# A change to a kernel

A Trainium2 kernel in raw Bass. Each change is traced through the code before it is run; then its result is given, and at the end why.

## The inputs

From the reference program:

~~~python
kernel_name = 'mk_flamingo_gated_d1_seqx_r8_79acd5'
~~~

The reference program's inputs, by name, type and shape:

~~~text
x: float32 [2, 512, 128]
ctx_1024: float32 [2, 154, 128]
g_xattn: float32 [1]
g_ffn: float32 [1]
L0_xattn_Wq: float32 [128, 128]
L0_xattn_Wk: float32 [128, 128]
L0_xattn_Wv: float32 [128, 128]
L0_xattn_Wo: float32 [128, 128]
L0_ffn_Wr: float32 [128, 8]
L0_ffn_W1: float32 [8, 128, 512]
L0_ffn_b1: float32 [8, 512]
L0_ffn_W2: float32 [8, 512, 128]
L0_ffn_b2: float32 [8, 128]
~~~

## The kernel

This version passes the check below. Parts that the changes do not touch are left out, as marked.

~~~python
from contextlib import ExitStack
import concourse.bass as bass
from concourse import mybir
F32 = mybir.dt.float32
F32R = mybir.dt.float32r
BF16 = mybir.dt.bfloat16
F16 = mybir.dt.float16
U32 = mybir.dt.uint32
ALU = mybir.AluOpType
ACT = mybir.ActivationFunctionType
AX = mybir.AxisListType
P = 128
B, S, D = 2, 512, 128
C = 154
H, HD = 16, 8
T = B * S
NT = T // P
QT = S // P
C1 = C - P
CP = P + 32
Q1 = S - P
E, F = 8, 512
FC = F // P
TOPK = 2
CAP = max(1, int(T * 1.25 / E))
SLOTS = TOPK * CAP
ST = -(-SLOTS // P)
LAST = SLOTS - (ST - 1) * P
ROW = 132
SCALE = float(HD) ** -0.5
NEG = -1e30
EPS = 1e-5
FAR = 8192.0
OW = HD + 1
NG = 4 * B
VW = 32
SPLIT_FIRST = 4
PRODUCTS = ((0, 0), (0, 1), (1, 0))
PARTS = 3
def groups_of_heads(qt):
    if qt == 0:
        return [(4 * n, 4, P) for n in range(4)]
    return [(0, 3, C), (3, 3, C), (6, 3, C), (9, 3, C), (12, 2, C), (14, 2, C)]
def build(nc, x, ctxT, gx, gf, wqT, wkT, wvT, woT, wr, w1, b1T, w2, b2T, out):
    with ExitStack() as stack:
        def sb(name, shape, dt=F32):
            return stack.enter_context(nc.sbuf_tensor(name, shape, dt))
        def psum(name, shape, dt=F32):
            return stack.enter_context(nc.psum_tensor(name, shape, dt))
        def sem(name):
            return stack.enter_context(nc.semaphore(name))
        slots = nc.dram_tensor("slots", (E * SLOTS, ROW), F32, kind="Internal").ap()
        results = nc.dram_tensor("results", (TOPK * T, D), F32, kind="Internal").ap()
        X = sb("X", [P, NT, D])
        CT = sb("CT", [P, B, P + 4 * 32])
        WQ, WK, WV, WO = (sb(n, [P, D]) for n in ("WQ", "WK", "WV", "WO"))
        WR = sb("WR", [P, E])
# ... lines 58 to 61 left out
        G = sb("G", [P, 2])
# ... lines 63 to 69 left out
        minus_one = sb("minus_one", [P, 1])
        pack_q = sb("pack_q", [P, 2, 4, 4, 4, HD], F32R)
        mask_q = sb("mask_q", [P, 4, P], BF16)
        mask_k0 = sb("mask_k0", [P, P], BF16)
# ... lines 74 to 99 left out
        k1 = shared[:, B * H * C:B * H * C + B * 4 * P].rearrange("p (b i j k) -> p b i j k", b=B, i=4, j=4)
        vs = sb("vs", [P, 2 * B, H, PARTS, HD], BF16)
        v0 = sb("v0", [P, B, H, VW], BF16)
        v1 = sb("v1", [P, B, 4, 4, VW], BF16)
        top = sb("top", [P, B, QT, H])
        top2 = sb("top2", [P, QT, H, 4 * HD], BF16)
        p0_all = sb("p0_all", [P, 2 * 4 * S])
        p0 = p0_all[:, :].rearrange("p (t j q) -> p t j q", t=2, j=4)
# ... lines 108 to 116 left out
        inv = sb("inv", [P, NG, QT, 4])
        attn = sb("attn", [P, QT, 4, 4, HD])
        attnT = CT[:, :, :].rearrange("p b k -> p (b k)")
        gate = sb("gate", [P, 2])
# ... lines 121 to 140 left out
        w1_part = w1_all[:, :].rearrange("p (e w f) -> p e w f", e=E, w=2)
        w2_low = sb("w2_low", [P, SPLIT_FIRST, 2, FC, D], F32R)
        w2_high = q_pack_all[:, 0:(E - SPLIT_FIRST) * 2 * FC * D].rearrange(
            "p (e w c d) -> p e w c d", e=E - SPLIT_FIRST, w=2, c=FC)
        def w1_whole(e):
            return W1[:, e % 2] if e < SPLIT_FIRST else w_late[:, e - SPLIT_FIRST, 0]
        def w2_whole(e):
            return W2[:, e % 2] if e < SPLIT_FIRST else w_late[:, e - SPLIT_FIRST, 1].rearrange(
                "p (c d) -> p c d", c=FC)
        def w2_part(e):
            return w2_low[:, e] if e < SPLIT_FIRST else w2_high[:, e - SPLIT_FIRST]
        y = p1[:, :, :].rearrange("p t (n d) -> p t n d", d=D)
        gelu_first = sb("gelu_first", [P, 1])
        yT = sb("yT", [P, 2, ST * P])
        result_of = sb("result_of", [P, E, ST], U32)
        yk = xn_all[:, :].rearrange("p (n k d) -> p n k d", k=TOPK, n=NT)
        fin = X
        sc = psum("sc", [P, 4, 512])
        sc1 = psum("sc1", [P, 512])
        av = psum("av", [P, 512])
        turn = [psum(f"turn{n}", [P, 512]) for n in range(2)]
        x_in = [sem(f"x_in{b}") for b in range(B)]
        ctx_in, ctx_rep, wk_in, wv_in, wq_in, wo_in, small_in = (
            sem(n) for n in ("ctx_in", "ctx_rep", "wk_in", "wv_in", "wq_in", "wo_in", "small_in"))
        w_in = [sem(f"w_in{e}") for e in range(E)]
        pool_step = sem("pool_step")
        zero_ready = sem("zero_ready")
        consts1, consts2, consts3 = sem("consts1"), sem("consts2"), sem("consts3")
        laid = sem("laid")
        vec_step = sem("vec_step")
        var_ready, rstd_ready, xn_ready = sem("var_ready"), sem("rstd_ready"), sem("xn_ready")
        kv_ps, kT_ready, v_copied, v_ready = (sem(n) for n in ("kv_ps", "kT_ready", "v_copied", "v_ready"))
        minus_ready, k_packed_ps, k_packed = sem("minus_ready"), sem("k_packed_ps"), sem("k_packed")
        q_packed_ps, q_packed = sem("q_packed_ps"), sem("q_packed")
        kT_split, kTr_first, kTr_ready, k_ready = sem("kT_split"), sem("kTr_first"), sem("kTr_ready"), sem("k_ready")
        xnT_ps, xnT_ready, q_ps, q_high, q_ready = (
            sem(n) for n in ("xnT_ps", "xnT_ready", "q_ps", "q_high", "q_ready"))
        turn_full, turn_free = sem("turn_full"), sem("turn_free")
        top_ready, pack_raw_ready, pack_ready = sem("top_ready"), sem("pack_raw_ready"), sem("pack_ready")
        sc_full, sc_free, pv_done = sem("sc_full"), sem("sc_free"), sem("pv_done")
        p_low, p1_low = sem("p_low"), sem("p1_low")
        oT_ready = sem("oT_ready")
        w_high, w_split, w_late_split = sem("w_high"), sem("w_split"), sem("w_late_split")
        fold_made = sem("fold_made")
        cleared, v_part, v_left = sem("cleared"), sem("v_part"), sem("v_left")
        gate_ready = sem("gate_ready")
        rows_ready = sem("rows_ready")
        onehot_ready, slot_ready = sem("onehot_ready"), sem("slot_ready")
        diff_ready, ediff_ready = sem("diff_ready"), sem("ediff_ready")
        sent = sem("sent")
        xs_in = [sem(f"xs_in{e}") for e in range(E)]
        xsT_high = sem("xsT_high")
        xsT_ps, xsT_ready = sem("xsT_ps"), sem("xsT_ready")
        h_ps, h_ready, h_split = sem("h_ps"), sem("h_ready"), sem("h_split")
        yT_ps, yT_ready, y_ps, y_ready = sem("yT_ps"), sem("yT_ready"), sem("y_ps"), sem("y_ready")
        back = [sem(f"back{n}") for n in range(2)]
        padded, result_rows = sem("padded"), sem("result_rows")
        yk_in = [sem(f"yk_in{n}") for n in range(4)]
        weights_ready, second_ready = sem("weights_ready"), sem("second_ready")
        fin_ready, stored = sem("fin_ready"), sem("stored")
        x_d = x.rearrange("(n p) d -> p n d", p=P)
        out_d = out.rearrange("(n p) d -> p n d", p=P)
        res_d = results.rearrange("(n p k) d -> p n (k d)", p=P, k=TOPK)
        blocks = ((0, QT), (QT, QT + 2), (QT + 2, NT))
        LATER = [(1, 0), (2, 0), (1, 1), (2, 1), (1, 2), (2, 2), (1, 3), (1, 4), (2, 3), (2, 4)]
        NPIECES = 4
        BESIDE = [(6, 0, 1), (7, 0, 2), (8, 0, 3)]
        BEHIND = [(5, 0, 0), (8, 0, 4)]
        maxima_todo = [(b, qt, *h) for b in range(B) for i in range(4) for qt in range(QT)
                       for h in groups_of_heads(qt) if h[0] // 4 == i]
        shares = (7, 4, 6, 6, 6, 5, 5, 5)
        maxima_first = maxima_todo[:shares[0]]
        FIRST_HEADS = 6
        def maxima_beside(g, n):
            todo = maxima_todo[sum(shares[:g + 1]):sum(shares[:g + 2])]
            cut = (0, 1, 2, 3, None)
            return todo[cut[n]:cut[n + 1]]
        turns = shares[0] * ["maximum"] + [("pack", 0)]
        for g in range(NG + 2):
            turns += ["maximum" for n in range(3) for _ in maxima_beside(g, n)]
            turns += [("fold", g - 2)] if g >= 2 else []
            turns += ["maximum" for _ in maxima_beside(g, 3)]
            turns += ["after" for when, _, _ in BESIDE if when == g]
            turns += [("pack", g + 1)] if g + 1 < NG else []
            turns += ["after" for when, _, _ in BEHIND if when == g]
        def fold_use(g):
            return sum(t[0] != "pack" for t in turns[:turns.index(("fold", g)) + 1])
        block = stack.enter_context(nc.Block())
        @block.sync
        def _(sp):
            sp.dma_start(X[:, 0:QT, :], x_d[:, 0:QT, :]).then_inc(x_in[0], 16)
            sp.dma_start(CT[:, :, 0:C], ctxT[:, :, 0:C]).then_inc(ctx_in, 16)
            sp.dma_start(CT[:, :, C:CP], ctxT[:, :, 0:CP - C]).then_inc(ctx_in, 16)
            sp.dma_start(X[:, QT:NT, :], x_d[:, QT:NT, :]).then_inc(x_in[1], 16)
            sp.dma_start(WV[:, :], wvT).then_inc(wv_in, 16)
            sp.wait_ge(zero_ready, 1)
            sp.dma_start(slots.rearrange("(p n) r -> p n r", p=P),
                         slot0[:, :].unsqueeze(1).to_broadcast([P, E * SLOTS // P, ROW])).then_inc(laid, 16)
            sp.dma_start(results.rearrange("(p n) d -> p n d", p=P),
                         zeros[:, :].unsqueeze(1).to_broadcast([P, TOPK * T // P, D])).then_inc(laid, 16)
            sp.dma_start(G[:, 0:1], gx.partition_broadcast(P)).then_inc(small_in, 16)
            sp.dma_start(G[:, 1:2], gf.partition_broadcast(P)).then_inc(small_in, 16)
            sp.dma_start(WR[:, :], wr).then_inc(small_in, 16)
            sp.dma_start(B1[:, :, :], b1T).then_inc(small_in, 16)
            sp.dma_start(WO[:, :], woT).then_inc(wo_in, 16)
            sp.dma_start(B2[:, :], b2T).then_inc(wo_in, 16)
            for e in range(E):
                if 2 <= e < SPLIT_FIRST:
                    sp.wait_ge(w_split, e - 1)
                if e == SPLIT_FIRST:
                    sp.wait_ge(p_low, 2 * NG)
                sp.dma_start(w1_whole(e), w1[e]).then_inc(w_in[e], 16)
                sp.dma_start(w2_whole(e), w2[e].rearrange("(c p) d -> p c d", p=P)).then_inc(w_in[e], 16)
            sp.wait_ge(sent, 16 * NT * TOPK)
            for e in range(E):
                full = slots[e * SLOTS:e * SLOTS + (ST - 1) * P, :].rearrange("(n p) r -> p n r", p=P)
                sp.dma_start(xs[:, e, 0:ST - 1, :], full).then_inc(xs_in[e], 16)
                sp.dma_start(xs[0:LAST, e, ST - 1, :],
                             slots[e * SLOTS + (ST - 1) * P:(e + 1) * SLOTS, :]).then_inc(xs_in[e], 16)
            for n in range(2):
                sp.wait_ge(back[n], 16 * E // 2 * ST)
            n = NT // NPIECES
            for c in range(NPIECES):
                sp.dma_start(yk[:, n * c:n * c + n].rearrange("p n k d -> p n (k d)"),
                             res_d[:, n * c:n * c + n, :]).then_inc(yk_in[c], 16)
            for c in range(NPIECES):
                sp.wait_ge(fin_ready, c + 1)
                sp.dma_start(out_d[:, n * c:n * c + n, :], fin[:, n * c:n * c + n, :]).then_inc(stored, 16)
            sp.wait_ge(stored, 16 * NPIECES)
        @block.gpsimd
        def _(pool):
            steps = [0]
            def step(ins):
                steps[0] += 1
                ins.then_inc(pool_step, 1)
                pool.wait_ge(pool_step, steps[0])
# ... lines 277 to 284 left out
            step(pool.affine_select(out=head_mask[:, :, :], in_=head_mask[:, :, :], compare_op=ALU.is_ge,
                                    fill=0.0, base=0, pattern=[[-HD, 4], [-32, 4]], channel_multiplier=1))
            pool.affine_select(out=head_mask[:, :, :], in_=head_mask[:, :, :], compare_op=ALU.is_ge,
                               fill=0.0, base=HD - 1, pattern=[[HD, 4], [32, 4]],
                               channel_multiplier=-1).then_inc(consts1, 1)
            step(pool.memset(minus_raw[:, :, :], 0.0))
            step(pool.affine_select(out=minus_raw[:, :, :], in_=minus_raw[:, :, :], compare_op=ALU.not_equal,
                                    fill=-1.0, base=-3 * HD, pattern=[[-32, 4], [-1, 2]],
                                    channel_multiplier=1))
            def packing(dst, part_of):
                for pair, part in enumerate(part_of):
                    m = dst[:, part, :, :, pair, :]
                    last = pool.affine_select(out=m, in_=m, compare_op=ALU.not_equal, fill=1.0, base=0,
                                              pattern=[[-HD, 4], [-32, 4], [-1, HD]], channel_multiplier=1)
                return last
            def root(tiles, n):
                pool.wait_ge(var_ready, n)
                nc.gpsimd.tensor_tensor(rstd[:, slice(*tiles)], mean_var[:, slice(*tiles), 1],
                                        half[:, slice(*tiles)], ALU.pow).then_inc(rstd_ready, 1)
# ... lines 304 to 316 left out
            pool.wait_ge(cleared, 2)
            step(pool.memset(v0[:, :, :, PARTS * HD:PARTS * HD + 1], 1.0))
            for j in range(4):
                step(pool.memset(v1[32 * j:32 * j + C1, :, :, j, PARTS * HD:PARTS * HD + 1], 1.0))
            step(pool.memset(block_mask[:, :], 1.0))
            step(pool.affine_select(out=block_mask[:, :], in_=block_mask[:, :], compare_op=ALU.is_ge,
# ... lines 323 to 325 left out
            def keys_for_max(b, h0):
                pool.tensor_tensor(kTr[:, b, h0:H],
                                   kT_part[:, 0, b, 0:C].unsqueeze(1).to_broadcast([P, H - h0, C]),
                                   head_mask[:, :, :].rearrange("p i j -> p (i j)")[:, h0:H].unsqueeze(2)
                                   .to_broadcast([P, H - h0, C]), ALU.mult).then_inc(kTr_ready, 1)
# ... lines 331 to 342 left out
            for b in range(B):
                pool.wait_ge(v_part, b + 1)
                pool.tensor_tensor(v_rest[:, b].rearrange("p b (h d) -> p b h d", h=H),
                                   v_rest[:, 1 - b].rearrange("p b (h d) -> p b h d", h=H),
                                   vs[:, :, :, b, :], ALU.subtract).then_inc(v_left, 1)
                pool.tensor_tensor(k1[:, b], k_pack[:, :, b, P:CP].unsqueeze(2).to_broadcast([P, 4, 4, 32]),
                                   block_mask[:, :].unsqueeze(1).unsqueeze(3).to_broadcast([P, 4, 4, 32]),
                                   ALU.mult).then_inc(k_ready, 1)
            step(pool.memset(fold[:, :, :], 0.0))
            for part in range(PARTS + 1):
                cols = fold[:, :, 0:HD] if part < PARTS else fold[:, :, HD:OW]
                step(pool.affine_select(out=cols, in_=cols, compare_op=ALU.not_equal, fill=1.0,
                                        base=-HD * part, pattern=[[-32, 4], [-1, HD if part < PARTS else 1]],
                                        channel_multiplier=1))
            pool.memset(upto[:, :], 1.0).then_inc(fold_made, 1)
# ... lines 358 to 371 left out
            def split_weights(n):
                e = n // 2
                pool.wait_ge(w_in[e], 32)
                w, part = ((w1_whole(e), w1_part[:, e]), (w2_whole(e), w2_part(e)))[n % 2]
                step(pool.tensor_copy(part[:, 0], w))
                last = pool.tensor_tensor(part[:, 1], w, part[:, 0], ALU.subtract)
                if n % 2:
                    last.then_inc(w_split, 1)
# ... lines 380 to 413 left out
        def _(act):
            act.dma_start(WK[:, :], wkT).then_inc(wk_in, 16)
            act.dma_start(WQ[:, :], wqT).then_inc(wq_in, 16)
            act.wait_ge(kv_ps, 1)
            act.activation(kT[:, :, :], sc1[:, 0:B * CP], ACT.Copy).then_inc(kT_ready, 1)
            def turned_rows(b):
                act.wait_ge(xnT_ps, b + 1)
                act.activation(xnT[:, b, :], sc[:, b, :], ACT.Copy).then_inc(xnT_ready, 1)
            def high_queries(b):
                act.wait_ge(q_ps, b + 1)
                act.activation(qT[:, 0, b, :], sc[:, 2 + b, :], ACT.Copy).then_inc(q_high, 1)
            def packing(n):
                act.wait_ge(pack_raw_ready, n + 1)
                act.activation((pack_k, pack_q)[n][:, :, :, :, :, :], pack_raw[:, n], ACT.Copy).then_inc(pack_ready, 1)
            turned_rows(0)
            packing(0)
            high_queries(0)
            act.wait_ge(minus_ready, 1)
            for i in range(4):
                act.wait_ge(k_packed_ps, i + 1)
                act.activation(k_pack[:, i], (sc1, av)[i % 2][:, 0:B * CP].rearrange("p (b k) -> p b k", b=B),
                               ACT.Identity, bias=minus_one[:, :]).then_inc(k_packed, 1)
            def split_values(part):
                if part:
                    act.wait_ge(v_left, part)
                else:
                    act.wait_ge(v_copied, 1)
                act.activation(vs[:, :, :, part, :],
                               v_rest[:, (part + 1) % 2].rearrange("p b (h d) -> p b h d", h=H),
                               ACT.Copy).then_inc(v_part, 1)
            turned_rows(1)
            packing(1)
            act.wait_ge(kv_ps, 2)
            act.activation(v_rest[:, 1].rearrange("p b d -> p (b d)"), av[:, :],
                           ACT.Copy).then_inc(v_copied, 1)
            split_values(0)
            high_queries(1)
            def pack(g):
                act.wait_ge(q_packed_ps, g + 1)
                act.activation(q_pack[:, g % 4, g // 4, :], turn[turns.index(("pack", g)) % 2][:, :],
                               ACT.Copy).then_inc(q_packed, 1)
            act.wait_ge(k_packed, 4)
            pack(0)
            split_values(1)
            act.wait_ge(small_in, 64)
            act.activation(gate[:, :], G[:, :], ACT.Tanh).then_inc(gate_ready, 1)
            def high_weights(e):
                act.wait_ge(w_in[e], 32)
                act.activation(w1_part[:, e, 0], w1_whole(e), ACT.Copy)
                act.activation(w2_part(e)[:, 0], w2_whole(e), ACT.Copy).then_inc(w_high, 1)
            def copy_values(g):
                act.wait_ge(pv_done, g + 1)
                if g >= 2:
                    act.wait_ge(turn_full, fold_use(g - 2))
                act.activation(oT[:, g % 2, :], av[:, :], ACT.Copy).then_inc(oT_ready, 1)
            for g in range(NG):
                t = g % 2
                if g >= 2:
                    act.wait_ge(p_low, 2 * g - 2)
                    act.wait_ge(p1_low, g - 1)
                    act.wait_ge(pv_done, g - 1)
                for pair in range(2):
                    heads = slice(2 * pair, 2 * pair + 2)
                    act.wait_ge(sc_full, 3 * g + pair + 1)
                    act.activation(p0[:, t, heads, :], sc[:, heads, :], ACT.Exp, scale=SCALE)
                    act.activation(p0_part[:, t, 0, heads, :], sc[:, heads, :], ACT.Exp,
                                   scale=SCALE).then_inc(sc_free, 1)
                if g + 1 < NG:
                    pack(g + 1)
                if g >= 1:
                    copy_values(g - 1)
                act.wait_ge(sc_full, 3 * g + 3)
                act.activation(p1[:, t, :], sc1[:, 0:Q1], ACT.Exp, scale=SCALE)
                act.activation(p1_part[:, t, 0, :], sc1[:, 0:Q1], ACT.Exp, scale=SCALE).then_inc(sc_free, 1)
                if g == 0:
                    split_values(2)
            copy_values(NG - 1)
            for e in range(SPLIT_FIRST, E):
                high_weights(e)
            for k, (t0, t1) in enumerate(blocks):
                act.wait_ge(diff_ready, k + 1)
                act.activation(ediff[:, t0:t1], diff[:, t0:t1], ACT.Exp).then_inc(ediff_ready, 1)
            def high_rows(e):
                act.wait_ge(xsT_ps, e + 1)
                if e >= 2:
                    act.wait_ge(h_ps, FC * (e - 1))
                act.activation(xsT[:, e % 2, 0, :], turn[e % 2][:, 0:SLOTS], ACT.Copy).then_inc(xsT_high, 1)
            def add_bias(e):
                act.wait_ge(yT_ps, e + 1)
                if e >= 2:
                    act.wait_ge(y_ps, e - 1)
                act.activation(yT[:, e % 2, 0:SLOTS], (sc1, av)[e % 2][:, 0:SLOTS], ACT.Identity,
                               bias=B2[:, e:e + 1]).then_inc(yT_ready, 1)
            act.activation(gelu_first[:, :], G[:, 0:1], ACT.Gelu)
            act.wait_ge(wo_in, 32)
            high_rows(0)
            for e in range(E):
                if e + 1 < E:
                    high_rows(e + 1)
                if e >= 2:
                    act.wait_ge(h_split, 2 * e - 2)
                else:
                    act.wait_ge(w_late_split, E - SPLIT_FIRST)
                for c in range(FC):
                    act.wait_ge(h_ps, FC * e + c + 1)
                    act.activation(hT[:, e % 2, c, :], sc[:, c, 0:SLOTS], ACT.Gelu,
                                   bias=B1[:, e, c:c + 1]).then_inc(h_ready, 1)
                if e:
                    add_bias(e - 1)
            add_bias(E - 1)
            n = NT // NPIECES
            act.wait_ge(weights_ready, 1)
            for c in range(NPIECES):
                act.wait_ge(yk_in[c], 16)
                for t in range(n * c, n * c + n):
                    last = act.activation(yk[:, t, 1, :], yk[:, t, 1, :], ACT.Copy, scale=weight[:, t, 1:2])
                last.then_inc(second_ready, 1)
        @block.tensor
        def _(pe):
            uses, full = [0], [0]
            occupied = [None, None]
            def bank(reader=None):
                n = uses[0] % 2
                uses[0] += 1
                if occupied[n]:
                    pe.wait_ge(*occupied[n])
                if reader is None:
                    full[0] += 1
                    reader = (turn_free, full[0])
                occupied[n] = reader
                return turn[n]
            pe.wait_ge(ctx_in, 32)
            pe.wait_ge(wk_in, 16)
            pe.matmul(sc1[:, 0:B * CP], WK[:, :], CT[:, :, 0:CP], start=True, stop=True).then_inc(kv_ps, 1)
            def queries(b):
                pe.wait_ge(xnT_ready, b + 1)
                pe.matmul(sc[:, 2 + b, :], WQ[:, :], xnT[:, b, :], start=True, stop=True).then_inc(q_ps, 1)
            def turn_rows(b):
                pe.wait_ge(xn_ready, b + 1)
                for t in range(QT):
                    mm = pe.transpose(sc[:, b, t * P:t * P + P], xn[:, QT * b + t, :], identf[:, :])
                mm.then_inc(xnT_ps, 1)
            pe.wait_ge(wq_in, 16)
# ... lines 557 to 584 left out
            def pack_dims(b, i, ps):
                for part in range(2):
                    pe.matmul(ps, pack_q[:, part, i].rearrange("p j s d -> p (j s d)"), qT[:, part, b, :],
                              start=(part == 0), stop=False, skip_group_check=True)
            def pack_maxima(i, ps):
                for t in range(QT):
                    mm = pe.matmul(ps[:, t * P:t * P + P],
                                   top2[:, t, 4 * i:4 * i + 4, :].rearrange("p j s -> p (j s)"), identb[:, :],
                                   start=False, stop=True, skip_group_check=True)
                return mm
            def scores(g, pair):
                b, i = divmod(g, 4)
                pe.wait_ge(q_packed, g + 1)
                if g:
                    pe.wait_ge(sc_free, 3 * g - 2 + pair)
                for j in (2 * pair, 2 * pair + 1):
                    q = slice(32 * j, 32 * j + 32)
                    pe.matmul(sc[:, j, :], k_pack[q, i, b, 0:P], q_pack[q, i, b, :], start=True, stop=False,
                              skip_group_check=True)
                    mm = pe.matmul(sc[:, j, 0:P], identb[:, :], mask_k0[:, :], start=False, stop=True,
                                   skip_group_check=True)
                mm.then_inc(sc_full, 1)
            def last_scores(g):
                b, i = divmod(g, 4)
                if g:
                    pe.wait_ge(sc_free, 3 * g)
                pe.matmul(sc1[:, 0:Q1], k1[:, b, i].rearrange("p j k -> p (j k)"), q_pack[:, i, b, P:S],
                          start=True, stop=False, skip_group_check=True)
                pe.matmul(sc1[:, 0:32], identb[:, :], mask_k1[:, :], start=False, stop=True,
                          skip_group_check=True).then_inc(sc_full, 1)
            def values(g):
# ... lines 616 to 618 left out
                for part in range(2):
# ... lines 620 to 623 left out
                    for j in range(4):
                        pe.matmul(av[32 * j:32 * j + VW, :], v0[:, b, 4 * j + i, :],
                                  p0_part[:, g % 2, part, j, :], start=(part == 0), stop=False,
                                  skip_group_check=True)
# ... lines 628 to 633 left out
            def fold_parts(g):
                pe.wait_ge(oT_ready, g + 1)
                pe.wait_ge(fold_made, 1)
                ps = bank()
                w = 4 * OW
                for t in range(QT):
                    mm = pe.matmul(ps[:, t * w:t * w + w], oT[:, g % 2, t * P:t * P + P],
                                   fold[:, :, :].rearrange("p j d -> p (j d)"), start=(t == 0), stop=True,
                                   skip_group_check=True)
                mm.then_inc(turn_full, 1)
                use_of["fold", g] = full[0]
# ... lines 645 to 686 left out
            def pack(g):
                b, i = divmod(g, 4)
                ps = bank((q_packed, g + 1))
                pack_dims(b, i, ps[:, :])
                pe.wait_ge(top_ready, g + 1)
                pack_maxima(i, ps).then_inc(q_packed_ps, 1)
            def project_values():
                pe.wait_ge(wv_in, 16)
                pe.wait_ge(ctx_rep, B)
                pe.wait_ge(k_packed, 4)
                for b in range(B):
                    pe.matmul(av[:, b * D:b * D + D], CT[:, b, 0:P], WV[:, :], start=(b == 0), stop=True,
                              skip_group_check=True)
                for b in range(B):
                    mm = pe.matmul(av[:, (B + b) * D:(B + b) * D + D], CT[:, b, P:P + 128], WV[:, :],
                                   start=False, stop=True, skip_group_check=True)
                mm.then_inc(kv_ps, 1)
# ... lines 704 to 714 left out
            pe.wait_ge(k_ready, 1)
            pe.wait_ge(consts3, 1)
            pe.wait_ge(q_ready, 2)
            for g in range(NG + 2):
                if g == 0:
                    pe.wait_ge(kTr_ready, 1)
                if g == 2:
                    pe.wait_ge(kTr_ready, 2)
                maxima(maxima_beside(g, 0))
                if g < NG:
                    scores(g, 0)
                maxima(maxima_beside(g, 1))
                if g < NG:
                    scores(g, 1)
                maxima(maxima_beside(g, 2))
                if g < NG:
                    last_scores(g)
                if g >= 2:
                    fold_parts(g - 2)
                maxima(maxima_beside(g, 3))
                for when, k, n in BESIDE:
                    if when == g:
                        post(k, n)
                if g == 1:
                    pe.wait_ge(v_ready, 5 * B)
                if 1 <= g <= NG:
                    values(g - 1)
                if g + 1 < NG:
                    pack(g + 1)
                if g == 3:
                    pe.wait_ge(k_ready, 2)
                for when, k, n in BEHIND:
                    if when == g:
                        post(k, n)
            for k, n in LATER:
                post(k, n)
            def gather(e):
                ps = turn[e % 2]
                pe.wait_ge(xs_in[e], 32)
                if e == 0:
                    pe.wait_ge(turn_free, full[0])
                if e > 1:
                    pe.wait_ge(xsT_ready, e - 1)
                for n in range(ST):
                    m = P if n < ST - 1 else LAST
                    mm = pe.transpose(ps[:, n * P:n * P + m], xs[0:m, e, n, 0:D], identf[0:m, 0:m])
                mm.then_inc(xsT_ps, 1)
            def up(e):
                if e < SPLIT_FIRST:
                    pe.wait_ge(w_split, e + 1)
                else:
                    pe.wait_ge(w_late_split, e - SPLIT_FIRST + 1)
                pe.wait_ge(xsT_ready, e + 1)
                if e == 0:
                    pe.wait_ge(sc_free, 3 * NG)
                for c in range(FC):
                    if e:
                        pe.wait_ge(h_ready, FC * (e - 1) + c + 1)
                    for wp, xp in PRODUCTS:
                        mm = pe.matmul(sc[:, c, 0:SLOTS], w1_part[:, e, wp, c * P:c * P + P],
                                       xsT[:, e % 2, xp, :], start=(wp == xp == 0), stop=(wp == 1))
                    mm.then_inc(h_ps, 1)
            def down(e):
                ps = (sc1, av)[e % 2][:, 0:SLOTS]
                if e >= 2:
                    pe.wait_ge(y_ready, e - 1)
                pe.wait_ge(h_split, 2 * e + 2)
                for c in range(FC):
                    for wp, hp in PRODUCTS:
                        mm = pe.matmul(ps, w2_part(e)[:, wp, c, :], hT_part[:, e % 2, hp, c, :],
                                       start=(c == 0 and wp == hp == 0), stop=(c == FC - 1 and wp == 1))
                mm.then_inc(yT_ps, 1)
            def turn_results(e):
                pe.wait_ge(yT_ready, e + 1)
                pe.wait_ge(padded, 1)
                for n in range(ST):
                    mm = pe.transpose((sc1, av)[e % 2][:, n * P:n * P + P], yT[:, e % 2, n * P:n * P + P],
                                      identf[:, :])
                mm.then_inc(y_ps, 1)
            gather(0)
            for e in range(E):
                if e + 1 < E:
                    gather(e + 1)
                up(e)
                if e >= 2:
                    turn_results(e - 2)
                if e:
                    down(e - 1)
            turn_results(E - 2)
            down(E - 1)
            turn_results(E - 1)
        @block.vector
        def _(dve):
            steps, uses, banks, norms = [0], [0], [0], [0]
            def step(ins):
                steps[0] += 1
                ins.then_inc(vec_step, 1)
                dve.wait_ge(vec_step, steps[0])
            def bank():
                uses[0] += 1
                dve.wait_ge(turn_full, uses[0])
                banks[0] += 1
                return turn[(banks[0] - 1) % 2]
            def pass_bank():
                banks[0] += 1
            def statistics(tiles, src):
                for t in range(*tiles):
                    last = dve.bn_stats(stats[:, t, :], src[:, t, :])
                step(last)
                for t in range(*tiles):
                    last = dve.bn_aggr(mean_var[:, t, :], stats[:, t, :])
                step(last)
                v = mean_var[:, slice(*tiles), 1]
                dve.tensor_scalar(v, v, EPS, None, ALU.add).then_inc(var_ready, 1)
            def layernorm(tiles, src, dst, ready):
                norms[0] += 1
                dve.wait_ge(rstd_ready, norms[0])
                for t in range(*tiles):
                    last = dve.tensor_scalar(dst[:, t, 0:D], src[:, t, :], mean_var[:, t, 0:1],
                                             rstd[:, t:t + 1], ALU.subtract, ALU.mult)
                last.then_inc(ready, 1)
            def maxima(todo):
                for b, qt, h0, nh, keys in todo:
                    ps = bank()
                    dve.tensor_reduce(top[:, b, qt, h0:h0 + nh],
                                      ps[:, 0:nh * keys].rearrange("p (h k) -> p h k", h=nh),
                                      AX.X, ALU.max).then_inc(turn_free, 1)
            def split_maxima(g):
                b, i = divmod(g, 4)
                dve.wait_ge(turn_free, uses[0])
                heads = slice(4 * i, 4 * i + 4)
                step(dve.tensor_copy(top2[:, :, heads, 3 * HD], top[:, b, :, heads]))
                dve.tensor_tensor(top2[:, :, heads, 3 * HD + 1], top[:, b, :, heads],
                                  top2[:, :, heads, 3 * HD], ALU.subtract).then_inc(top_ready, 1)
            def low_parts(g):
                t = g % 2
                if g >= 2:
                    dve.wait_ge(pv_done, g - 1)
                for pair in range(2):
                    dve.wait_ge(sc_free, 3 * g + pair + 1)
                    heads = slice(2 * pair, 2 * pair + 2)
                    dve.tensor_tensor(p0_part[:, t, 1, heads], p0[:, t, heads], p0_part[:, t, 0, heads],
                                      ALU.subtract).then_inc(p_low, 1)
            def normalise(g):
                ps = bank()[:, 0:QT * 4 * OW].rearrange("p (t j d) -> p t j d", t=QT, j=4)
                step(dve.reciprocal(inv[:, g], ps[:, :, :, HD]))
                dve.tensor_tensor(attn[:, :, g % 4], ps[:, :, :, 0:HD],
                                  inv[:, g].unsqueeze(3).to_broadcast([P, QT, 4, HD]),
                                  ALU.mult).then_inc(turn_free, 1)
            def copy_turned(dst, k):
                t0, t1 = blocks[k]
                ps = bank()
                dve.tensor_copy(dst[:, t0 % QT * P:t0 % QT * P + (t1 - t0) * P],
                                ps[:, 0:(t1 - t0) * P]).then_inc(turn_free, 1)
            def residual(k):
                tiles = slice(*blocks[k])
                ps = bank()
                dve.wait_ge(gate_ready, 1)
                dve.scalar_tensor_tensor(x1[:, tiles, :].rearrange("p t d -> p (t d)"),
                                         ps[:, 0:(tiles.stop - tiles.start) * D], gate[:, 0:1],
                                         X[:, tiles, :].rearrange("p t d -> p (t d)"),
                                         ALU.mult, ALU.add).then_inc(turn_free, 1)
                dve.wait_ge(turn_free, uses[0])
                statistics(blocks[k], x1)
            def choose(k):
                t0, t1 = blocks[k]
                n = t1 - t0
                cols = slice(TOPK * t0, TOPK * t1)
                ps = bank()
                dve.tensor_copy(logits[:, t0:t1, :].rearrange("p t e -> p (t e)"),
                                ps[:, 0:n * E]).then_inc(turn_free, 1)
                dve.wait_ge(turn_free, uses[0])
                for t in range(t0, t1):
                    last = dve.max(best[:, t, :], logits[:, t, :])
                step(last)
                for t in range(t0, t1):
                    last = dve.max_index(best_at[:, t, :], best[:, t, :], logits[:, t, :])
                step(last)
                step(dve.tensor_copy(chosen[:, t0:t1, :], best_at[:, t0:t1, 0:TOPK]))
                dve.wait_ge(consts3, 2)
                oh = onehot[:, t0:t1].rearrange("p t k e -> p (t k) e")
                dve.tensor_tensor(oh, expert_no[:, :].unsqueeze(1).to_broadcast([P, n * TOPK, E]),
                                  chosen[:, t0:t1, :].rearrange("p t k -> p (t k)").unsqueeze(2)
                                  .to_broadcast([P, n * TOPK, E]), ALU.is_equal).then_inc(onehot_ready, 1)
                dve.tensor_tensor(diff[:, t0:t1], best[:, t0:t1, 1], best[:, t0:t1, 0],
                                  ALU.subtract).then_inc(diff_ready, 1)
                dve.wait_ge(onehot_ready, k + 1)
                step(dve.tensor_tensor(picked[:, cols, :].rearrange("p (t k) e -> p t (k e)", k=TOPK),
                                       oh.rearrange("p (t k) e -> p t (k e)", k=TOPK),
                                       base[:, :, :].rearrange("p k e -> p (k e)").unsqueeze(1)
                                       .to_broadcast([P, n, TOPK * E]), ALU.mult))
                step(dve.tensor_reduce(first[:, cols], picked[:, cols, :], AX.X, ALU.add))
            def place(k):
                t0, t1 = blocks[k]
                cols = slice(TOPK * t0, TOPK * t1)
                ps = bank()
                dve.tensor_tensor(picked[:, cols, :],
                                  ps[:, 0:(t1 - t0) * TOPK * E].rearrange("p (c e) -> p c e", e=E),
                                  onehot[:, t0:t1].rearrange("p t k e -> p (t k) e"),
                                  ALU.mult).then_inc(turn_free, 1)
                dve.wait_ge(turn_free, uses[0])
                step(dve.tensor_reduce(rank[:, cols], picked[:, cols, :], AX.X, ALU.add))
                dve.tensor_scalar(over[:, cols], rank[:, cols], float(CAP), FAR, ALU.is_gt, ALU.mult)
                step(dve.tensor_tensor(first[:, cols], first[:, cols], rank[:, cols], ALU.add))
                dve.tensor_tensor(slot_of[:, cols], first[:, cols], over[:, cols],
                                  ALU.add).then_inc(slot_ready, 1)
            dve.memset(pack_raw[:, :, :, :, :, :, :], 0.0).then_inc(cleared, 1)
            dve.wait_ge(x_in[0], 16)
            statistics((0, QT), X)
            dve.memset(v0[:, :, :, :], 0.0)
            dve.memset(v1[:, :, :, :, :], 0.0).then_inc(cleared, 1)
            layernorm((0, QT), X, xn, xn_ready)
            dve.wait_ge(consts2, 1)
            dve.tensor_reduce(minus_one[:, :], minus_raw[:, :, :], AX.XY, ALU.add).then_inc(minus_ready, 1)
            dve.wait_ge(kT_ready, 1)
            step(dve.tensor_copy(kT_part[:, 0], kT[:, :, :]))
            dve.tensor_tensor(kT_part[:, 1], kT[:, :, :], kT_part[:, 0], ALU.subtract).then_inc(kT_split, 1)
            dve.tensor_tensor(kTr[:, 0, 0:FIRST_HEADS],
                              kT_part[:, 0, 0, 0:C].unsqueeze(1).to_broadcast([P, FIRST_HEADS, C]),
                              head_mask[:, :, :].rearrange("p i j -> p (i j)")[:, 0:FIRST_HEADS].unsqueeze(2)
                              .to_broadcast([P, FIRST_HEADS, C]), ALU.mult).then_inc(kTr_first, 1)
            dve.wait_ge(x_in[1], 16)
            statistics((QT, NT), X)
            dve.memset(top2[:, :, :, :], 0.0).then_inc(cleared, 1)
            layernorm((QT, NT), X, xn, xn_ready)
            def place_values():
                dve.wait_ge(v_part, PARTS)
                dve.wait_ge(consts3, 1)
                for b in range(B):
                    dve.tensor_copy(v0[:, b, :, 0:PARTS * HD], vs[:, b].rearrange("p h s d -> p h (s d)")).then_inc(v_ready, 1)
                for b in range(B):
                    last_keys = vs[:, B + b].rearrange("p (j i) s d -> p i j (s d)", i=4)
                    for j in range(4):
                        q = slice(32 * j, 32 * j + C1)
                        dve.tensor_copy(v1[q, b, :, j, 0:PARTS * HD], last_keys[q, :, j, :]).then_inc(v_ready, 1)
            def low_queries(b):
                dve.wait_ge(q_high, b + 1)
                dve.tensor_tensor(qT[:, 1, b, :], sc[:, 2 + b, :], qT[:, 0, b, :],
                                  ALU.subtract).then_inc(q_ready, 1)
            low_queries(0)
            dve.wait_ge(cleared, 3)
            maxima(maxima_first)
            split_maxima(0)
            pass_bank()
            low_queries(1)
            def after(k, n):
                if n == 0:
                    copy_turned(attnT, k)
                if n == 1:
                    residual(k)
                if n == 2:
                    copy_turned(rowsT, k)
                if n == 3:
                    choose(k)
                if n == 4:
                    place(k)
            for g in range(NG + 2):
                for n in range(3):
                    maxima(maxima_beside(g, n))
                    if g == n == 1:
                        place_values()
                if g >= 2:
                    normalise(g - 2)
                if g + 1 < NG:
                    maxima(maxima_beside(g, 3))
                    split_maxima(g + 1)
                for when, k, n in BESIDE:
                    if when == g:
                        after(k, n)
                if g + 1 < NG:
                    pass_bank()
                if g < NG:
                    low_parts(g)
                if g == 6:
                    layernorm(blocks[0], x1, rows, rows_ready)
                for when, k, n in BEHIND:
                    if when == g:
                        after(k, n)
            for k, n in LATER:
                after(k, n)
                if (k, n) == (2, 1):
                    layernorm(blocks[1], x1, rows, rows_ready)
                    layernorm(blocks[2], x1, rows, rows_ready)
            dve.wait_ge(ediff_ready, len(blocks))
            step(dve.tensor_scalar(weight[:, :, 1], ediff[:, :], 1.0, None, ALU.add))
            step(dve.reciprocal(diff[:, :], weight[:, :, 1]))
            step(dve.tensor_scalar(weight[:, :, 0], diff[:, :], gate[:, 1:2], None, ALU.mult))
            dve.tensor_tensor(weight[:, :, 1], weight[:, :, 0], ediff[:, :], ALU.mult).then_inc(weights_ready, 1)
            def low_rows(e):
                dve.wait_ge(xsT_high, e + 1)
                dve.tensor_tensor(xsT[:, e % 2, 1, :], turn[e % 2][:, 0:SLOTS], xsT[:, e % 2, 0, :],
                                  ALU.subtract).then_inc(xsT_ready, 1)
            def results_out(e):
                dve.wait_ge(y_ps, e + 1)
                if e >= 2:
                    dve.wait_ge(back[e % 2], 16 * ST * (e // 2))
                dve.tensor_copy(y[:, e % 2, :, :], (sc1, av)[e % 2][:, 0:ST * D]
                                .rearrange("p (n d) -> p n d", d=D)).then_inc(y_ready, 1)
            def split_hidden(e):
                t = e % 2
                if e >= 2:
                    dve.wait_ge(yT_ps, e - 1)
                for c in range(0, FC, 2):
                    dve.wait_ge(h_ready, FC * e + c + 2)
                    h = hT[:, t, c:c + 2, :]
                    step(dve.tensor_copy(hT_part[:, t, 0, c:c + 2, 0:SLOTS], h))
                    dve.tensor_tensor(hT_part[:, t, 1, c:c + 2, 0:SLOTS], h, hT_part[:, t, 0, c:c + 2, 0:SLOTS],
                                      ALU.subtract).then_inc(h_split, 1)
            dve.memset(yT[:, :, SLOTS:ST * P], 0.0).then_inc(padded, 1)
            for e in range(SPLIT_FIRST, E):
                dve.wait_ge(w_high, e - SPLIT_FIRST + 1)
                dve.tensor_tensor(w1_part[:, e, 1], w1_whole(e), w1_part[:, e, 0], ALU.subtract)
                dve.tensor_tensor(w2_part(e)[:, 1], w2_whole(e), w2_part(e)[:, 0],
                                  ALU.subtract).then_inc(w_late_split, 1)
            low_rows(0)
            for e in range(E):
                if e + 1 < E:
                    low_rows(e + 1)
                if e >= 2:
                    results_out(e - 2)
                split_hidden(e)
                if e == 0:
                    for n in range(E):
                        dve.wait_ge(xs_in[n], 32)
                    dve.tensor_tensor(result_of[:, :, 0:ST - 1], xs[:, :, 0:ST - 1, D],
                                      choice_row[:, 0:ST - 1].unsqueeze(1).to_broadcast([P, E, ST - 1]),
                                      ALU.add).then_inc(result_rows, 1)
                    dve.tensor_tensor(result_of[0:LAST, :, ST - 1], xs[0:LAST, :, ST - 1, D],
                                      choice_row[0:LAST, ST - 1:ST].to_broadcast([LAST, E]),
                                      ALU.add).then_inc(result_rows, 1)
            results_out(E - 2)
            results_out(E - 1)
            n = NT // NPIECES
            for c in range(NPIECES):
                tiles = slice(n * c, n * c + n)
                dve.wait_ge(yk_in[c], 16)
                for t in range(n * c, n * c + n):
                    last = dve.scalar_tensor_tensor(fin[:, t, :], yk[:, t, 0, :], weight[:, t, 0:1],
                                                    x1[:, t, :], ALU.mult, ALU.add)
                step(last)
# ... lines 1055 to 1057 left out
def kernel(x, ctx_1024, g_xattn, g_ffn, L0_xattn_Wq, L0_xattn_Wk, L0_xattn_Wv, L0_xattn_Wo,
# ... lines 1059 to 1061 left out
    from concourse.bass_utils import run_bass_kernel_spmd
    woT = np.transpose(np.reshape(L0_xattn_Wo, (D, 4, 4, HD)), (2, 1, 3, 0)).reshape(D, D)
    arrays = {
        "x": np.reshape(x, (T, D)),
# ... lines 1066 to 1080 left out
    for name, a in arrays.items():
        arrays[name] = a = np.ascontiguousarray(a)
        args.append(nc.dram_tensor(name, a.shape, mybir.dt.from_np(a.dtype), kind="ExternalInput").ap())
    out = nc.dram_tensor("out", (T, D), F32, kind="ExternalOutput").ap()
# ... lines 1085 to 1088 left out
~~~

## The check

Each version is built for the chip and then run in the instruction-level simulator with its race detector on. The run must end, and the outputs must be finite and agree with the reference within bounds. A version can fail by a data race, a semaphore race, a deadlock, NaN or inf, wrong values, a read of memory that it has not written, or a refusal by the build. The simulator fills memory that was never written with NaN and refuses most reads of bytes that still belong to an earlier tile.

## Change 1, to the kernel above

~~~diff
--- before.py
+++ after.py
@@ -204,8 +204,8 @@
         blocks = ((0, QT), (QT, QT + 2), (QT + 2, NT))
         LATER = [(1, 0), (2, 0), (1, 1), (2, 1), (1, 2), (2, 2), (1, 3), (1, 4), (2, 3), (2, 4)]
         NPIECES = 4
-        BESIDE = [(6, 0, 1), (7, 0, 2), (8, 0, 3)]
-        BEHIND = [(5, 0, 0), (8, 0, 4)]
+        BESIDE = [(6, 0, 0), (7, 0, 2)]
+        BEHIND = [(6, 0, 1), (7, 0, 3), (8, 0, 4)]
         maxima_todo = [(b, qt, *h) for b in range(B) for i in range(4) for qt in range(QT)
                        for h in groups_of_heads(qt) if h[0] // 4 == i]
         shares = (7, 4, 6, 6, 6, 5, 5, 5)
~~~

### Trace

1. The diff, hunk by hunk.
   - `BESIDE` goes from `[(6, 0, 1), (7, 0, 2), (8, 0, 3)]` to `[(6, 0, 0), (7, 0, 2)]`.
   - `BEHIND` goes from `[(5, 0, 0), (8, 0, 4)]` to `[(6, 0, 1), (7, 0, 3), (8, 0, 4)]`.
   - Five tasks of block 0 are involved: 0 copies `attnT`, 1 is `residual`, 2 copies `rowsT`, 3 is `choose`, 4 is `place`. They touch the two `turn` banks, `turn_full`, `turn_free`, `attn`, `attnT`, `x1`, `rows`, and through them `var_ready` and `rstd_ready`.

2. Do the engines still agree on the bank order? The `turns` list, the tensor loop and the vector loop all derive from the same two lists. At g=6 each runs the g=6 maxima, fold 4 and the last maxima, then `(0,0)`, the bank for pack 7, and `(0,1)`. `pass_bank()` stands between the two loops over the lists on the vector side, and `pack(g + 1)` stands there on the tensor side. At g=7 the last iteration with `g + 1 < NG` is already past (NG is 8), so no pack follows and `(0,2)`, `(0,3)` come in sequence. Parity holds, and `fold_use` is computed from the changed list.

3. Is `attn` still batch 0 when task 0 reads it? `normalise(g)` writes `attn[:, :, g % 4]`. At g=5, `normalise(3)` fills slot 3, so slots 0 to 3 hold batch 0. The old `(5,0,0)` came then. At g=6, `normalise(4)` writes slot 0 with batch 1 before the new `(6,0,0)`.

4. Is that write ordered against the tensor engine's read in `post(0, 0)`? Maxima number 22 per batch, 44 in all, and `shares` sums to 44. For g=6 the share is `shares[7]` = 5, cut as 1, 1, 1, 2. So two maxima follow fold 4 before task 0. On the printed `bank()`, with one bank per maximum as `turns` and the vector engine count, the second takes fold 4's bank and waits for its `turn_free`, which is the increment at the end of `normalise(4)`. The read therefore follows the write: not a race, but slot 0 carries batch 1's heads. That would give finite wrong values in batch 0, if the run ends. (The bodies of `post` and `maxima` are partly left out.)

5. Does the vector engine still satisfy its own waits at g=6? The order in its loop is: the `BESIDE` loop with `after(0, 0)`; `pass_bank()`; `low_parts(6)`; then `if g == 6: layernorm(blocks[0], x1, rows, rows_ready)`; then the `BEHIND` loop with `after(0, 1)`. Formerly `after(0, 1)` was in the `BESIDE` loop of g=6, ahead of the layernorm.

6. What does that layernorm wait for? `norms[0] += 1` and `dve.wait_ge(rstd_ready, norms[0])`. The two earlier calls, on `(0, QT)` and `(QT, NT)`, used 1 and 2, so this one waits for 3. `rstd_ready` rises in `root`, which does `pool.wait_ge(var_ready, n)` and then `.then_inc(rstd_ready, 1)`.

7. Who raises `var_ready` to 3? `statistics` ends with `.then_inc(var_ready, 1)`. It is called for `(0, QT)` and `(QT, NT)`, giving 2, and then only inside `residual`. The third call is `residual(0)`, that is `after(0, 1)`, now behind the layernorm on the same queue. The Trainium skill's page on PSUM states that the VectorE queue is strict FIFO, so the later instructions cannot pass the blocked wait.

8. Could another increment open the wait? The calls of `root` sit in left-out lines of the pool program, yet the printed definition ties each to `var_ready` reaching `n`. Tiles of block 0's `x1` statistics exist only after `residual(0)`. In the printed lines nothing else increments `rstd_ready`. With `var_ready` at 2, the third root cannot be released, so `rstd_ready` stays at 2 and the vector engine waits for 3.

9. What follows elsewhere? The tensor engine may issue task 1's matmuls into `turn`, but its bank is never freed; the scalar engine starves for `p_low` beyond 14. The cycle is vector engine → pool root → vector engine's own later statistics. `(7, 0, 2)` and `(7, 0, 3)` are never reached on the vector engine.

10. Could something fail earlier than the stop? `attnT` shares `CT`; `project_values` read it long before, and `pe.wait_ge(v_ready, 5 * B)` at g=1 stands on values derived from that read. The next overwrite of `attn`, `normalise(5)`, lies at g=7 and is not reached. No earlier race appears.

11. Weighing: two faults stand. The stale batch in `attn` would be wrong values, seen only in a finished output. The layernorm ahead of its own residual stops the vector engine at g=6 on every schedule, so the output is never produced. The forecast is a deadlock.

Verdict before the run: it deadlocks (chance of passing: 2 in 100).

### Result

The version deadlocked.

~~~text
DeadlockException: Deadlock detected!
simulate(): machine quiescent with 10 timeline(s) still parked — deadlock:
  Core 0: DVE waits for PL, PL waits for DVE.
  Core 0: DVE is stuck at I-1945 (TensorScalarPtr, kernel.py:833): rstd_ready (Sem125) is 2 and must be >= 3. PL I-302 (TensorTensor, kernel.py:302) would add 1, but PL is stuck at it; 2 more instructions would add to it.
  Core 0: PL is stuck at I-302 (TensorTensor, kernel.py:302): var_ready (Sem124) is 2 and must be >= 3. DVE I-1963 (TensorScalarPtr, kernel.py:828) would add 1, but comes 14 instructions after I-1945, where DVE is stuck; 2 more instructions would add to it.
  Core 0: ACT is stuck at I-605 (EventSemaphore, just before kernel.py:468): pv_done (Sem152) is 6 and must be >= 7. PE I-1258 (Matmult, kernel.py:630) would add 1, but comes 15 instructions after I-1240, where PE is stuck; 1 more instruction would add to it.
  Core 0: SP is stuck at I-77 (DMACopy, kernel.py:252): p_low (Sem153) is 14 and must be >= 16. DVE I-1972 (TensorTensor, kernel.py:856) would add 1, but comes 19 instructions after I-1945, where DVE is stuck; 1 more instruction would add to it.
  Core 0: PE is stuck at I-1240 (EventSemaphore, just before kernel.py
~~~

## Trying a fix

Steps 5 to 8 found the stop: DVE's I-1945 needs `rstd_ready` 3, PL's I-302 needs `var_ready` 3, and I-1963 is 14 instructions later. The layernorm must follow the `BEHIND` loop. Steps 3 and 4 found the hidden stale `attn`; task 0 must precede `normalise(4)`.

~~~diff
--- before.py
+++ after.py
@@ -205,6 +205,6 @@
         LATER = [(1, 0), (2, 0), (1, 1), (2, 1), (1, 2), (2, 2), (1, 3), (1, 4), (2, 3), (2, 4)]
         NPIECES = 4
-        BESIDE = [(6, 0, 0), (7, 0, 2)]
-        BEHIND = [(6, 0, 1), (7, 0, 3), (8, 0, 4)]
+        BESIDE = [(7, 0, 2)]
+        BEHIND = [(5, 0, 0), (6, 0, 1), (7, 0, 3), (8, 0, 4)]
         maxima_todo = [(b, qt, *h) for b in range(B) for i in range(4) for qt in range(QT)
                        for h in groups_of_heads(qt) if h[0] // 4 == i]
@@ -986,9 +986,9 @@
                 if g < NG:
                     low_parts(g)
-                if g == 6:
-                    layernorm(blocks[0], x1, rows, rows_ready)
                 for when, k, n in BEHIND:
                     if when == g:
                         after(k, n)
+                if g == 6:
+                    layernorm(blocks[0], x1, rows, rows_ready)
             for k, n in LATER:
                 after(k, n)
~~~

At g=6 `residual(0)` now raises `var_ready` to 3 before the layernorm waits, and rows are ready before task 2 at g=7. Task 0 at g=5 again reads batch 0. The bank order still derives from both lists. The remaining risk is `choose(0)` at g=7, one turn earlier: left-out aliases, or a left-out wait in `post` or the pool program, could object. A pass is likely. Chance of passing: 84 in 100.

The patched version passed the check.

The pass confirms that the two hunks together suffice; it does not test either alone, and the patched version was not run on a chip. The patch cures the stop, with no wait added. It keeps `(6, 0, 1)` and `(7, 0, 3)` in `BEHIND`, but gives up the move of task 0. `(5, 0, 0)` in `BESIDE` would also put that task between `normalise(3)` and `normalise(4)`, untried.

## Why change 1 failed

The deciding rule: where a wait can be released only by way of an instruction on the same engine's queue, that instruction must be issued ahead of the wait; here the dependence runs through another engine's step. The order is in the code, and the Trainium skill's PSUM page states that the VectorE queue is strict FIFO. Before the change, `(6, 0, 1)` in `BESIDE` protected the layernorm. A chip would hang too (not run): the same waits are in its program.

The trace in hindsight. Steps 5 to 8 decided it, and the message bears them out. Step 8 leaned on left-out calls of `root`; the message closes that doubt, since it shows the Pool engine at that call.

Step 9 is false in "the scalar engine starves for `p_low` beyond 14". ACT's largest `p_low` wait in that loop is 2 * 7 - 2 = 12, already met. ACT is stuck on `pv_done`, at 6 and needing 7, which is `copy_values(6)`; it is SP that waits for `p_low` 16 with 14 there.

The second fault, `attn` slot 0 overwritten by `normalise(4)` before task 0, was never run to an output, so no run shows it. It rests on steps 3 and 4, and on the body of `post`, which is left out. The patched version does not have it, since `(5, 0, 0)` is back in `BEHIND`.

To carry over. When a task moves between two lists that one loop runs at different points, check what stands between those points: here a layernorm whose wait only the moved task's own statistics can release.
